# A change to a kernel

A Trainium2 kernel in raw Bass. Each change is traced through the code before it is run; then its result is given, and at the end why.

## The inputs

The reference program's inputs, by name, type and shape:

~~~text
x: float32 [2, 2048, 512]
ctx_1024: float32 [2, 128, 512]
L0_xattn_Wq: float32 [512, 512]
L0_xattn_bq: float32 [512]
L0_xattn_Wk: float32 [512, 512]
L0_xattn_bk: float32 [512]
L0_xattn_Wv: float32 [512, 512]
L0_xattn_bv: float32 [512]
L0_xattn_Wo: float32 [512, 512]
L0_xattn_bo: float32 [512]
L0_ffn_router_w: float32 [16, 512]
L0_ffn_correction_bias: float32 [16]
L0_ffn_gate_w: float32 [16, 512, 128]
L0_ffn_up_w: float32 [16, 512, 128]
L0_ffn_down_w: float32 [16, 128, 512]
L0_ffn_shared_gate_w: float32 [1024, 512]
L0_ffn_shared_up_w: float32 [1024, 512]
L0_ffn_shared_down_w: float32 [512, 1024]
~~~

## The kernel

This version passes the check below. Parts that the changes do not touch are left out, as marked.

~~~python
from contextlib import ExitStack
import numpy as np
import concourse.bass as bass
from concourse import mybir
F32 = mybir.dt.float32
F16 = mybir.dt.float16
ALU = mybir.AluOpType
ACT = mybir.ActivationFunctionType
AX_X = mybir.AxisListType.X
P = 128
B, L, D = 2, 2048, 512
M = 128
TOP_K = int(2 * np.log(L))
E, H = 16, 128
# ... lines 15 to 17 left out
KC = D // P
S = B * L
T = S // P
TB = 4
NB = S // (P * TB)
BLK = P * TB
NA = L // P
PTW = M + L + M
EARLY = L - BLK
STEPS = (((0, L // 2), (L // 2, EARLY)), ((0, EARLY),))
# ... lines 28 to 37 left out
HALF = NB // B
# ... lines 39 to 48 left out
LAST = range(FIRST * SH, S // BLK * SH)
OLD = (6, 7, 7)
OUT_AT, IN_AT, QUARTER_AT = (10, 16, 22, 28), (36, 42, 48, 54), (60, 68, 76, 84)
OLD_IN = {-1: (0, 1), 0: (2, 3), 1: (4, 5), 2: (6, 7), 7: (8, 9), 9: (10, 11), 11: (12, 13), 12: (14, 15), 16: (16, 17), 18: (18, 19)}
X1_IN = {4: (24, 25), 5: (26, 27), 13: (28, 29), 14: (30, 31)}
# ... lines 54 to 59 stand in the diff
ROUND = 12582912.0
GONE = -3.0e38
C_ID, C_ONES, C_J0, C_J1, C_IS, C_T = 0, 128, 132, 260, 388, 516
C_END = C_T + NA * P
R_EXP, R_BLK, R_TRI = 0, E, E + COLUMNS
R_END = R_TRI + P
def constants():
# ... lines 67 to 69 left out
    c[:, C_ONES:C_ONES + 4] = [1, 1, 1, -1]
# ... lines 71 to 78 left out
    for a in range(NA):
# ... lines 80 to 87 left out
        self.engine, self.semaphore, self.count = engine, semaphore, 0
# ... lines 89 to 96 left out
def build(nc, x, ctxT, wk, wqT, wv, wo, biases, bo, cb, routerT, gu_w, dn_w, const, const_r, out):
    with ExitStack() as ctx:
        def sem(name):
            return ctx.enter_context(nc.semaphore(name))
        KB = 1024
# ... lines 102 to 113 left out
        wk_sb, wq_sb = view(0, [KC, D]), view(8 * KB, [KC, D])
        wv_sb, wo_sb = view(16 * KB, [KC, D]), view(24 * KB, [KC, D])
        ctx_sb = view(32 * KB, [KC, B * M])
        kT, vT = view(36 * KB, [KC, B * M]), view(40 * KB, [KC, B * M])
# ... lines 118 to 123 left out
        skew_c = [view(o + 80 * KB, [L]), view(o + 88 * KB, [L])]
        skew_d = [view(o + 88 * KB, [L]), view(24 * KB, [L])]
# ... lines 126 to 129 left out
        vo = view(o1 + 10368, [B, D])
# ... lines 131 to 138 left out
        pt = [view(o2, [PTW]), view(o1, [PTW])]
        c_sb, c_t = view(o2 + 9216, [C_T]), view(o2 + 16 * KB, [NA * P])
# ... lines 141 to 187 left out
        bias_sb = little(3 * KC)
        bqk = little(B)
# ... lines 190 to 199 left out
        var8, std8, rstd8, nmr8 = ([by_block[:, (2 + i) * NB + q, :] for q in range(NB)] for i in range(4))
        mv = little(TB * 2).rearrange("p (t s) -> p t s", t=TB)
        var_eps, std, rstd = (little(TB) for _ in range(3))
        sums = little(2 * NA).rearrange("p (v a) -> p v a", v=2)
        mirrored = little(2 * (NA + 1)).rearrange("p (v a) -> p v a", v=2)
        even_s = little(NA)
        even_w = little(2 * NA)
# ... lines 207 to 210 left out
        ones_row, spare, inv_b = row_of.bitcast(F32), little(1), little(B)
# ... lines 212 to 221 left out
        bank = [ctx.enter_context(nc.psum_tensor(f"bank{i}", [P, 512], F32)) for i in range(8)]
        bank16 = [bk[:, :].bitcast(F16) for bk in bank]
        pt_dram = nc.dram_tensor("pt_dram", [B, P, PTW], F32)
        g_dram = nc.dram_tensor("g_dram", [B, M + L], F32)
# ... lines 226 to 246 left out
        def skewed(b, start, pitch, first, end):
            return bass.AP(pt_dram, b * P * PTW + start + first, [[pitch, P], [1, end - first]])
        s_const, s_tables, s_kw2 = sem("identity_in"), sem("tables_in"), sem("wk_in_2")
        s_kw, s_qw, s_vw, s_ow = (sem(n) for n in ("wk_in", "wq_in", "wv_in", "wo_in"))
        s_x = [sem(f"x_in{q}") for q in range(NB)]
        s_misc = sem("router_in")
        s_mm, s_mm_sb = sem("projection_done"), sem("projection_saved")
        s_var, s_std, s_xn = sem("var_ready"), sem("std_ready"), sem("xn_ready")
        s_nmr, s_xna = sem("shift_ready"), sem("xn_ready_by_act")
        s_tp, s_tp_sb = sem("transposed"), sem("transposes_saved")
        s_pt, s_pt_sb = sem("pt_done"), sem("pt_saved")
        s_ptw = [sem(f"pt_written{b}") for b in range(B)]
        s_sk, s_sk2 = ([sem(f"skew_{part}_in{b}") for b in range(B)] for part in ("early", "late"))
        s_u, s_u_sb = sem("sums_done"), sem("sums_saved")
        s_ev, s_ev_sb = sem("even_done"), sem("even_saved")
        s_mT, s_mT_sb = sem("mean_done"), sem("mean_saved")
        s_cand, s_cand_in = sem("candidates_ready"), sem("candidates_in")
        s_best, s_exp = sem("best_ready"), sem("exp_done")
        s_list, s_list_in, s_tile_exp = sem("chosen_ready_by_tile"), sem("chosen_in_by_tile"), sem("tile_exp_done")
        s_total, s_inv = sem("total_spread"), sem("total_inverted")
        s_g, s_gw = sem("g_ready"), sem("g_written")
        s_xbo, s_warm = sem("x_plus_bo"), sem("zeros_ready")
        s_st = [sem("circulant_in0"), sem("circulant_in1")]
        s_at, s_x1, s_bn = sem("attention_done"), sem("x1_ready"), sem("bn_stats_done")
# ... lines 271 to 310 left out
        for k, olds in enumerate(OLD):
            turns += [(FIRST + k, (FIRST + k) * TB + t) for t in range(TB)]
            turns += [(FIRST + k, m) for m in range(sum(OLD[:k]), sum(OLD[:k + 1]))]
        of_block = [[n for n, (k, m) in enumerate(turns) if k == FIRST + b] for b in range(len(OLD))]
# ... lines 315 to 328 left out
        def _(sp):
            def x_in(q):
                sp.dma_start(x_sb[:, TB * q:TB * q + TB, :], x_rows[q]).then_inc(s_x[q], 16)
            sp.dma_start(bias_sb, biases).then_inc(s_kw, 16)
            sp.dma_start(ctx_sb, ctxT).then_inc(s_kw, 16)
            sp.dma_start(wk_sb[:, 0:KC // 2, :], wk[:, 0:KC // 2, :]).then_inc(s_kw, 16)
            sp.dma_start(wk_sb[:, KC // 2:KC, :], wk[:, KC // 2:KC, :]).then_inc(s_kw2, 16)
            x_in(0)
            sp.dma_start(wq_sb, wqT).then_inc(s_qw, 16)
            sp.dma_start(c_sb[:, 0:C_J0], const[:, 0:C_J0]).then_inc(s_const, 16)
            for q in range(1, HALF):
                x_in(q)
            sp.dma_start(c_sb[:, C_J0:C_T], const[:, C_J0:C_T]).then_inc(s_tables, 16)
            sp.dma_start(c_t, const[:, C_T:C_END]).then_inc(s_tables, 16)
            x_in(HALF)
            sp.dma_start(bo_sb, bo).then_inc(s_misc, 16)
            sp.dma_start(rt32, routerT).then_inc(s_misc, 16)
# ... lines 346 to 362 stand in the diff
                sp.dma_start(pt_dram[b][:, 0:M], pt[b][:, 0:M]).then_inc(s_ptw[b], 16)
                sp.wait_ge(s_ptw[b], 16 * (len(STEPS[b]) + 2))
                sp.dma_start(skew_c[b][:, EARLY - M:L], skewed(b, 2 * M - 1, PTW - 1, EARLY - M, L)).then_inc(s_sk2[b], 16)
                sp.dma_start(skew_d[b][:, EARLY:L], skewed(b, 1, PTW + 1, EARLY, L)).then_inc(s_sk2[b], 16)
                sp.dma_start(skew_d[b][:, 0:M], skewed(b, 1, PTW + 1, 0, M)).then_inc(s_sk2[b], 16)
            def candidates_in(b):
                sp.wait_ge(s_cand, b + 1)
                sp.dma_start(row_c[b][0:1, :].rearrange("o (a n) -> o a n", n=CW), cand[0:NA, :]).then_inc(s_cand_in, 16)
            def chosen_in(b):
                sp.wait_ge(s_list, b + 1)
                sp.dma_start(chosen_l[0:NA, :], row_l[b][0:1, :].rearrange("o (a n) -> o a n", n=CW + 1)
                             ).then_inc(s_list_in, 16)
            def delays(b):
                sp.wait_ge(s_g, b + 1)
                sp.dma_start(g_dram[b, M:M + L].rearrange("(a p) -> a p", p=P), weights[0:NA, :]).then_inc(s_gw, 16)
                sp.dma_start(g_dram[b:b + 1, 0:M], weights[NA - 1:NA, :]).then_inc(s_gw, 16)
                sp.wait_ge(s_gw, 32 * (b + 1))
            def circulant(k, j):
                sp.dma_start(st[j], bass.AP(g_dram, (k // (NB // B)) * (M + L) + k % (NB // B) * BLK + 1, [[1, P], [1, BLK]])
                             ).then_inc(s_st[j], 16)
            def x1_out(k):
                sp.wait_ge(s_x1, TB * (k + 1))
                sp.dma_start(x1_rows[k], x_sb[:, k * TB:k * TB + TB, :]).then_inc(s_x1w, 16)
            def second_norm_out(k, j):
                sp.wait_ge(*((s_hi, k) if k else (s_hi0, TB)))
                sp.dma_start(xr_rows[k][:, :, 0:D], hi16[j]).then_inc(s_xrw[j], 16)
                sp.wait_ge(*((s_lo, k) if k else (s_lo0, TB)))
                sp.dma_start(xr_rows[k][:, :, D:2 * D], lo16[j]).then_inc(s_xrw[j], 16)
            def next_circulant(k):
                sp.wait_ge(s_at, TB * (k - 1))
                circulant(k, k % 2)
            def turned(k, dst):
                sp.wait_ge(s_xrw[k % 2], 32 * (k // 2 + 1))
                return sp.dma_start_transpose(dst, xr_dram[k * BLK:(k + 1) * BLK, :])
# ... lines 397 to 399 left out
            def turned_in(k, dst):
                sp.wait_ge(s_xt, 16 * k)
                turned(k, dst).then_inc(s_xt, 16)
# ... lines 403 to 410 left out
                sp.dma_start(stage_r[j][:, 0:2 * D], item3(gu_w, SH + n)).then_inc(s_stage_r[j], 16)
                sp.dma_start(stage_r[j][:, 2 * D:3 * D], item3(dn_w, SH + n)).then_inc(s_stage_r[j], 16)
# ... lines 413 to 437 stand in the diff
            x1_out(2)
            chosen_in(1)
            delays(1)
            next_circulant(4)
            second_norm_out(2, 0)
            for_router(2)
            x1_out(3)
            next_circulant(5)
            sp.wait_ge(s_x1w, 16 * 4)
            x1_in(0)
            for n in range(3, NB):
                second_norm_out(n, n % 2)
# ... lines 450 to 454 left out
                if n + 3 < NB:
                    next_circulant(n + 3)
# ... lines 457 to 538 left out
            for n, (k, m) in enumerate(turns):
# ... lines 540 to 548 left out
        def _(pe):
            mm, turn = nc.tensor.matmul, nc.tensor.transpose
            def project(dst, lhs, rhs):
                for k in range(KC):
                    last = mm(dst, lhs(k), rhs(k), start=(k == 0), stop=(k == KC - 1))
                last.then_inc(s_mm, 1)
            def turn_first(q):
                for p, t in enumerate(ORDER):
# ... lines 557 to 567 stand in the diff
                    pe.wait_ge(s_pt_sb, q - 1)
                b = q // HALF
                for k in range(KC):
                    last = mm(bank[4 + q % 2][:, :], g_sb[:, k, b * M:b * M + M], xnT[q % 2][:, k, :],
                              start=(k == 0), stop=(k == KC - 1))
# ... lines 573 to 604 stand in the diff
                mm(e, c_sb[:, C_ID:C_ID + P], sums, start=True, stop=False)
                mm(e, c_sb[:, C_J0:C_J0 + P], mirrored[:, :, 0:NA], start=False, stop=False)
                mm(e, c_sb[:, C_J1:C_J1 + P], mirrored[:, :, 1:NA + 1], start=False, stop=True).then_inc(s_ev, 1)
            def mean_correlation(b):
                pe.wait_ge(s_ev_sb, 3 * (b + 1))
                m = bank[7][0:NA, 64:64 + P]
                mm(m, even_s, c_sb[:, C_IS:C_IS + P], start=True, stop=False)
                for a in range(NA):
                    last = mm(m, even_w[:, NA - a:2 * NA - a], c_t[:, a * P:a * P + P],
                              start=False, stop=(a == NA - 1))
                last.then_inc(s_mT, 1)
            def spread_total(b, dst):
                pe.wait_ge(s_exp, b + 1)
                mm(dst, ones_row[0:1, :], total[0:1, :], start=True, stop=True).then_inc(s_total, 1)
            def attention(n, t, b):
                mm(bank[b][:, :], st[n % 2][:, t * P:t * P + P], vo[:, n // HALF, :], start=True, stop=True
                   ).then_inc(s_at, 1)
            pe.wait_ge(s_warm, 1)
            for i in range(WARM):
                mm(bank[6][:, :], zeros[:, 0:P], zeros, start=True, stop=True)
            pe.wait_ge(s_kw, 48)
            for k in range(KC):
                if k == KC // 2:
                    pe.wait_ge(s_kw2, 16)
                for c in range(KC):
                    last = mm(bank[c][:, 0:M], wk_sb[:, k, c * P:c * P + P], column(ctx_sb, k, 0),
                              start=(k == 0), stop=(k == KC - 1))
                    if k == KC - 1:
                        last.then_inc(s_mm, 1)
            pe.wait_ge(s_mm_sb, 4)
            for k in range(KC):
                last = mm(bank[7][:, 2 * M:2 * M + 1], column(kT, k, 0), bias_sb[:, k:k + 1],
                          start=(k == 0), stop=(k == KC - 1))
            last.then_inc(s_mm, 1)
            pe.wait_ge(s_qw, 16)
            for c in range(KC):
                if c == 3:
                    pe.wait_ge(s_mm_sb, 5)
                project(bank[4 + c][:, 0:M], lambda k: wq_sb[:, k, c * P:c * P + P], lambda k: column(kT, k, 0))
            pe.wait_ge(s_const, 16)
            turn_first(0)
            pe.wait_ge(s_mm_sb, 9)
            second_k(0)
            second_k(1)
            turn_first(1)
            correlate(0)
            turn_first(2)
            correlate(1)
# ... lines 653 to 713 stand in the diff
                    for m, (xv, wp, c) in enumerate((xv, wp, c) for xv, wp in PARTS for c in range(KC)):
                        last = mm(bank[7][:, 256 + t * E:256 + t * E + E], rows[:, xv * KC + c, t * P:t * P + P],
                                  (rt_hi, rt_lo)[wp][:, c, :], start=(m == 0), stop=(m == 3 * KC - 1))
                last.then_inc(s_lg, 1)
            def shared_half(g, half):
                k, c = g // SH, g % SH
# ... lines 720 to 727 stand in the diff
                pe.wait_ge(s_shl, g + 1)
                if c == 0:
                    pe.wait_ge(s_x1s, g // SH * TB)
                for t in range(TB):
                    for n, (hv, wp) in enumerate(PARTS):
                        last = mm(bank[2 + t][:, :], s_hb[:, g % 2, hv, t * P:t * P + P], (dn_hi_s, dn_lo_s)[wp][:, c, :],
                                  start=(c == 0 and n == 0), stop=(c == SH - 1 and n == 2))
                last.then_inc(s_sd, 1)
            def places():
                pe.wait_ge(s_chosen, 1)
                mm(bank[6][:, :], tri16, chosen, start=True, stop=False)
                for t in range(T - 1, 1, -1):
                    mm(bank[6][:, t * E:T * E], ones16, chosen[:, 0:(T - t) * E], start=False, stop=False,
                       skip_group_check=True)
                mm(bank[6][:, :], ones16, chosen_after[:, 0:T * E], start=False, stop=True)
                for t in range(T):
                    last = mm(bank[7][:, 0:E], ones16, chosen[:, t * E:t * E + E], start=(t == 0), stop=(t == T - 1))
                last.then_inc(s_rank, 1)
            def tokens(tiles):
                for t in range(*tiles):
                    pe.wait_ge(s_hot, t + 1)
                    for i in range(TOP_E):
                        last = mm(bank[6][:, 0:COLUMNS], hot_row[t % 4][:, i, :], hot_blk[t % 4][:, i, :],
                                  start=(t == i == 0), stop=(t == T - 1 and i == TOP_E - 1))
                    last.then_inc(s_hot_used, 1)
            def next_attention(n, t):
                if t == 0:
                    pe.wait_ge(s_st[n % 2], 16 * (n // 2 + 1))
                pe.wait_ge(s_x1, n * TB + t)
                attention(n, t, 6)
            for g in range(FIRST * SH):
# ... lines 759 to 777 left out
                    places()
                if g:
# ... lines 780 to 789 stand in the diff
                if g:
                    shared_down(g - 1)
# ... lines 792 to 795 left out
                if g == 4:
                    pe.wait_ge(s_lgs, 2)
                    spread_total(1, bank[7][:, 200:201])
                if g in ROUTE:
# ... lines 800 to 803 left out
                    if n == 2:
                        pe.wait_ge(s_inv, 2)
# ... lines 806 to 823 left out
            def gate_up(s, e):
# ... lines 825 to 835 left out
                for n, (xv, wp, kc) in enumerate((xv, wp, kc) for xv, wp in PARTS for kc in range(KC)):
                    last = mm(bank[2 + j][:, 0:2 * H], rows[:, xv * KC + kc, :],
# ... lines 838 to 914 left out
        def _(act):
            A = nc.scalar.activation
            def save_pt(q):
                b, n = q // HALF, q % HALF
                act.wait_ge(s_pt, q + 1)
                src, bias = bank[4 + q % 2], bqk[:, b:b + 1]
                if n == 0:
                    A(pt[b][:, M + L:PTW], src[:, 0:M], ACT.Identity, bias=bias)
                if n == 3:
                    A(pt[b][:, 0:M], src[:, BLK - M:BLK], ACT.Identity, bias=bias)
                A(pt[b][:, M + n * BLK:M + (n + 1) * BLK], src[:, :], ACT.Identity, bias=bias).then_inc(s_pt_sb, 1)
            def first_std(q):
                act.wait_ge(s_var, q + 1)
                A(std8[q], var8[q], ACT.Sqrt).then_inc(s_std, 1)
            def normalise(q):
                act.wait_ge(s_nmr, q + 1)
                for t in (2, 3):
                    if q:
                        act.wait_ge(s_tp, (q - 1) * TB + TURN_AT[t] + 1)
                    A(xn[:, t, :], x_sb[:, q * TB + t, :], ACT.Identity, bias=nmr8[q][:, t:t + 1],
                      scale=rstd8[q][:, t:t + 1]).then_inc(s_xna, 1)
            def save_turned(q):
                if q >= 2:
                    act.wait_ge(s_pt, q - 1)
                for p, t in enumerate(ORDER):
                    act.wait_ge(s_tp, q * TB + p + 1)
                    A(xnT[q % 2][:, :, t * P:t * P + P], bank[t][:, :].rearrange("p (k n) -> p k n", k=KC), ACT.Copy
                      ).then_inc(s_tp_sb, 1)
            def save_columns(dst, c, b, src, bias):
                if bias is None:
                    op = A(dst[:, c, b * M:b * M + M], src, ACT.Copy)
                else:
                    op = A(dst[:, c, b * M:b * M + M], src, ACT.Identity, bias=bias_sb[:, bias * KC + c:bias * KC + c + 1])
                op.then_inc(s_mm_sb, 1)
            act.wait_ge(s_warm, 1)
            A(spare, zeros[:, 0:1], ACT.Sqrt)
            for c in range(KC):
                act.wait_ge(s_mm, c + 1)
                save_columns(kT, c, 0, bank[c][:, 0:M], 1)
            act.wait_ge(s_mm, 5)
            A(bqk[:, 0:1], bank[7][:, 2 * M:2 * M + 1], ACT.Copy).then_inc(s_mm_sb, 1)
            first_std(0)
            normalise(0)
            for c in range(KC):
                act.wait_ge(s_mm, 5 + c + 1)
                save_columns(g_sb, c, 0, bank[4 + c][:, 0:M], None)
            for q in range(1, HALF):
                first_std(q)
                save_turned(q - 1)
                normalise(q)
                if q >= 2:
                    save_pt(q - 2)
            save_turned(3)
            save_pt(2)
            first_std(4)
            normalise(4)
            save_pt(3)
            act.wait_ge(s_mm, 13)
# ... lines 973 to 987 stand in the diff
                    act.wait_ge(s_total, b)
                A(top_e[0:1, :], best[0:1, :], ACT.Exp, bias=negmax[0:1, :], accum_out=total[0:1, :]).then_inc(s_exp, 1)
            def tile_exp(b):
                act.wait_ge(s_list_in, 16 * (b + 1))
                if b:
                    act.wait_ge(s_gw, 32 * b)
                act.wait_ge(s_mT_sb, b + 1)
# ... lines 995 to 1009 stand in the diff
            def second_hi(k, j):
                act.wait_ge(s_xn2, TB * k)
                if k >= 2:
                    act.wait_ge(s_xrw[j], 32 * (k // 2))
                A(hi16[j], xn, ACT.Copy).then_inc(s_hi, 1)
            def save_logits(k):
                act.wait_ge(s_lg, k + 1)
                dst = early if k < 2 else scores
                A(dst[:, k * TB * E:k * TB * E + TB * E], bank[7][:, 256:256 + TB * E], ACT.Copy).then_inc(s_lgs, 1)
            def shared_weights_hi(n):
                j = stage_of(n)
                act.wait_ge(s_stage[j], 32 * (n // 2 % 2 + 1))
                if n == 0:
                    act.wait_ge(s_mm, 28)
                    act.wait_ge(s_lo0, TB)
                if n == 4:
                    act.wait_ge(s_u, 2)
# ... lines 1027 to 1035 stand in the diff
            act.wait_ge(s_sk[0], 64)
            act.wait_ge(s_sk2[0], 48)
# ... lines 1038 to 1052 stand in the diff
            def silu(g):
                act.wait_ge(s_sg, g + 1)
                act.wait_ge(s_sh32, g)
                A(s_silu, bank[0][:, :], ACT.Silu, scale=1.0 / WS).then_inc(s_ss, 1)
            def h_hi(g):
# ... lines 1058 to 1060 left out
                A(s_hb[:, g % 2, 0, :], s_h, ACT.Copy).then_inc(s_shh, 1)
            def routed_weights_hi(n):
                w = stage_r[n % 2]
                act.wait_ge(s_stage_r[n % 2], 32 * (n // 2 + 1))
                A(gu_hi_r[:, n, :], w[:, 0:2 * D], ACT.Copy, scale=WS)
                A(dn_hi_r[:, n, :], w[:, 2 * D:3 * D], ACT.Copy, scale=WS).then_inc(s_wrd_r, 1)
                act.wait_ge(s_wrd_r, n + 1)
                A(w, w, ACT.Copy, scale=WS).then_inc(s_whi_r, 1)
            converted = 0
            for g in range(FIRST * SH):
                if g - 1 in ROUTE:
                    save_logits(ROUTE[g - 1])
                if g == 3:
                    tile_exp(1)
                if g in NORM and g:
                    second_hi(NORM[g], NORM[g] % 2)
                if g == 0:
                    act.wait_ge(s_ptw[1], 48)
                silu(g)
                if g == 0:
                    second_hi(1, 1)
                if g - 1 in ATTEND:
                    second_std(ATTEND[g - 1])
                h_hi(g)
                if g == 2 * SH:
                    for src in (early, scores[:, 2 * TB * E:]):
                        at_col = 0 if src is early else 2 * TB * E
                        act.wait_ge(s_lgs, NB)
                        A(scores[:, at_col:at_col + src.shape[1]], src, ACT.Sigmoid, scale=1.0 / WS).then_inc(s_sig, 1)
# ... lines 1090 to 1101 left out
            def silu_hi(s, n):
# ... lines 1103 to 1106 left out
                A(r_silu[:, j, :], bank[2 + j][:, 0:P], ACT.Silu, scale=1.0 / WS).then_inc(s_rs, 1)
# ... lines 1108 to 1110 left out
                A(r_hb[:, j, 0, :], r_h[:, j, :], ACT.Copy).then_inc(s_rhh, 1)
            def save_y(s, n, before):
# ... lines 1113 to 1115 left out
                A(y_sb[n % 4], bank[6 + n % 2][:, :], ACT.Copy, scale=1.0 / WS).then_inc(s_ye, 1)
# ... lines 1117 to 1131 left out
            for n in LAST:
                act.wait_ge(s_sg, n + 1)
                act.wait_ge(s_sh32, n)
                A(s_silu, bank[GATE_UP[n % 2][0]][:, :], ACT.Silu, scale=1.0 / WS).then_inc(s_ss, 1)
                h_hi(n)
        @block.vector
        def _(dve):
            link = Links(dve, s_dve)
            V = nc.vector
            def save_sums(b):
                dve.wait_ge(s_u, b + 1)
                u = bank[4 if b else 6][:, 0:2 * NA].rearrange("p (a v) -> p v a", v=2)
                V.tensor_copy(sums, u).then_inc(s_u_sb, 1)
                V.tensor_copy(mirrored[:, :, 0:1], u[:, :, 0:1]).then_inc(s_u_sb, 1)
                V.tensor_copy(mirrored[:, :, 1:NA + 1], u[:, :, ::-1]).then_inc(s_u_sb, 1)
            def save_even(b):
                dve.wait_ge(s_ev, b + 1)
                V.tensor_copy(even_s, bank[7][:, 0:NA]).then_inc(s_ev_sb, 1)
                V.tensor_copy(even_w[:, 0:NA], bank[7][:, NA:2 * NA]).then_inc(s_ev_sb, 1)
                V.tensor_copy(even_w[:, NA:2 * NA], bank[7][:, NA:2 * NA]).then_inc(s_ev_sb, 1)
            def save_mean(b):
# ... lines 1153 to 1155 left out
                V.tensor_copy(meanT[0:NA, :], bank[7][0:NA, 64:64 + P]).then_inc(s_mT_sb, 1)
            def best_of_tiles(b):
                m, k = meanT[0:NA, :], masked[0:NA, :]
# ... lines 1159 to 1161 left out
                link.done(V.max(cand[0:NA, 0:8], m))
                link.done(V.match_replace(k, cand[0:NA, 0:8], m, GONE))
                V.max(cand[0:NA, 8:16], k).then_inc(s_cand, 1)
            def best_of_all(b):
# ... lines 1166 to 1177 left out
                link.start(V.tensor_scalar(l3[:, :, CW:CW + 1], best[0:1, 0:1].unsqueeze(1).broadcast_to([1, NA, 1]),
# ... lines 1179 to 1183 left out
            def tile_weights(b):
                m, k, w = meanT[0:NA, :], masked[0:NA, :], weights[0:NA, :]
                dve.wait_ge(s_list_in, 16 * (b + 1))
                link.done(V.match_replace(k, chosen_l[0:NA, 0:8], m, GONE))
                link.done(V.match_replace(k, chosen_l[0:NA, 8:16], k, GONE))
                dve.wait_ge(s_tile_exp, b + 1)
# ... lines 1190 to 1200 stand in the diff
                link.wait()
                V.tensor_scalar(var8[q], mv8[q][:, :, 1], EPS, None, ALU.add).then_inc(s_var, 1)
            def normalise(q):
                m, r = mv8[q], rstd8[q]
                dve.wait_ge(s_std, q + 1)
                link.done(V.reciprocal(r, std8[q]))
                V.scalar_tensor_tensor(nmr8[q], m[:, :, 0], -1.0, r, ALU.mult, ALU.mult).then_inc(s_nmr, 1)
                for t in (0, 1):
                    if q:
                        dve.wait_ge(s_tp, (q - 1) * TB + TURN_AT[t] + 1)
                    V.tensor_scalar(xn[:, t, :], x_sb[:, q * TB + t, :], m[:, t, 0:1], r[:, t:t + 1],
                                    ALU.subtract, ALU.mult).then_inc(s_xn, 1)
            V.memset(zeros, 0.0).then_inc(s_warm, 1)
            for q in range(HALF):
                moments(q)
                normalise(q)
            for q in (4, 5):
                moments(q)
            normalise(4)
# ... lines 1220 to 1224 left out
            V.tensor_copy(id16, c_sb[:, C_ID:C_ID + P]).then_inc(s_rt, 1)
            V.tensor_copy(tri16, cr_sb[:, R_TRI:R_TRI + P])
            V.memset(chosen_after[:, 0:E], 0.0)
            V.tensor_copy(places16, cr_sb[:, R_BLK:R_BLK + COLUMNS])
            V.memset(ones_row[0:1, :], 1.0)
# ... lines 1230 to 1244 stand in the diff
                dve.wait_ge(s_at, m + 1)
                dve.wait_ge(s_xbo, m + 1)
                V.scalar_tensor_tensor(xr, bank[b][:, :], inv_b[:, n // HALF:n // HALF + 1], xr, ALU.mult, ALU.add
                                       ).then_inc(s_x1, 1)
                settled(dve)
                dve.wait_ge(s_x1, m + 1)
                V.bn_stats(stats[:, t, :], xr).then_inc(s_bn, 1)
# ... lines 1252 to 1258 left out
            def second_normalise(n):
                dst, s_done = (xn, s_xn2) if n else (xn_b0, s_xn0)
                dve.wait_ge(s_std2, n + 1)
                V.reciprocal(rstd, std).then_inc(s_rstd, 1)
                dve.wait_ge(s_rstd, n + 1)
                if n == 0:
                    dve.wait_ge(s_mm, 18)
# ... lines 1266 to 1270 left out
                for t in range(TB):
                    V.tensor_scalar(dst[:, t, :], x_sb[:, n * TB + t, :], mv[:, t, 0:1], rstd[:, t:t + 1],
# ... lines 1273 to 1288 left out
            def shared_weights_lo(n):
# ... lines 1290 to 1293 left out
                V.scalar_tensor_tensor(gu_lo_s[:, n, :], stage_gu[j], WS, gu_hi_s[:, n, :], ALU.mult, ALU.subtract)
                V.scalar_tensor_tensor(dn_lo_s[:, n, :], stage_dn[j], WS, dn_hi_s[:, n, :], ALU.mult, ALU.subtract
# ... lines 1296 to 1315 stand in the diff
            shared_weights_lo(2)
            def chunk(g):
# ... lines 1318 to 1321 left out
                if g == 5:
                    invert_total(1)
                    dve.wait_ge(s_inv, 2)
                if g == 3:
                    tile_weights(1)
                if g in ATTEND:
                    x1_tile(ATTEND[g], 0, 6)
                    x1_tile(ATTEND[g], 1, 6)
                if g - 1 in ATTEND:
                    x1_tile(ATTEND[g - 1], 2, 6)
# ... lines 1332 to 1334 left out
                    x1_tile(ATTEND[g - 1], 3, 6)
# ... lines 1336 to 1347 left out
            def tiles(v, n=E):
# ... lines 1349 to 1354 left out
            link.done(V.tensor_tensor(tiles(biased), tiles(scores), cb_sb.unsqueeze(1).broadcast_to([P, T, E]), ALU.add))
# ... lines 1356 to 1369 left out
            gs, rank, beats = tiles(m1, GROUPS), tiles(m2, GROUPS), tiles(m3, GROUPS)
# ... lines 1371 to 1419 left out
            src, dst = first_a, first_b
            for d in (1, 2, 4, 8):
                link.start(V.tensor_copy(dst[:, 0:d], src[:, 0:d]))
                link.done(V.tensor_tensor(dst[:, d:E], src[:, d:E], src[:, 0:E - d], ALU.add))
                src, dst = dst, src
# ... lines 1425 to 1550 left out
        def _(pool):
            pool.iota(token_int, pattern=[[P, T]], base=0, channel_multiplier=1).then_inc(s_ids, 1)
            pool.wait_ge(s_misc, 64)
            def add_bo(q):
                pool.wait_ge(s_xn, 2 * (q + 1))
                pool.wait_ge(s_xna, 2 * (q + 1))
                for t in range(TB):
                    xq = x_sb[:, q * TB + t, :]
                    pool.tensor_tensor(xq, xq, bo_sb, ALU.add).then_inc(s_xbo, 1)
# ... lines 1560 to 1569 left out
            for q in range(4):
                add_bo(q)
            pool.wait_ge(s_mm, 18)
            pool.wait_ge(s_st[0], 16)
            for n in range(2):
# ... lines 1575 to 1585 stand in the diff
            for n in range(4, 6):
                shared_weights_in(n)
# ... lines 1588 to 1607 left out
            def gather(s, r, at, dst, done, following):
# ... lines 1609 to 1611 left out
                pool.indirect_dma_start(
                    out=dst, out_offset=None, in_=xr_dram[:, :],
# ... lines 1614 to 1616 left out
            def gather_known(at):
                s = order[at]
                if s % 4 == 3:
                    dst, done = xd[s // 4 % 2], s_xd[s // 4 % 2]
# ... lines 1621 to 1624 left out
                else:
                    dst, done = xg[:, s % 4, :], s_xg[s % 4]
                    if s >= 4:
                        pool.wait_ge(s_tx, on_tensor(s) - 2)
                gather(s, at % 8, at, dst, done, order[at + 1] if at + 1 < BLOCKS else None)
# ... lines 1630 to 1632 left out
            with pool.Fori(1, LOOPED + 1) as i:
                for r, n in enumerate(IN_EIGHT):
                    if n % 4 == 3:
                        dst, done = xd[n // 4], s_xd[n // 4]
                        pool.wait_ge(s_dt[n // 4], 16 * i)
                    else:
                        dst, done = xg[:, n % 4, :], s_xg[n % 4]
# ... lines 1640 to 1694 left out
~~~

## The check

Each version is built for the chip and then run in the instruction-level simulator with its race detector on. The run must end, and the outputs must be finite and agree with the reference within bounds. A version can fail by a data race, a semaphore race, a deadlock, NaN or inf, wrong values, a read of memory that it has not written, or a refusal by the build. The simulator fills memory that was never written with NaN and refuses most reads of bytes that still belong to an earlier tile.

## Change 1, to the kernel above

~~~diff
--- before.py
+++ after.py
@@ -54,6 +54,8 @@
 TURN_IN = (3, 6, 8, 10)
 TURNS_AT = (0, 1, 1, 2, *(1, 2) * 8, 1, 1, 1, 1)
 RING = 4
+SUM_AT = {**{(0, 0, 2 * i + 3): i for i in range(1, 5)}, **{(0, 1, 2 * i - 9): i for i in range(5, 11)},
+          (1, 0, 1): 0, **{(1, 0, 2 * i - 19): i for i in range(11, NA)}}
 WEIGHTS = {0: (3, 4), 1: (5,), 4: (6,), 5: (7,)}
 WARM = 6
 ID_MID = S / 2.0
@@ -346,17 +348,14 @@
             sp.dma_start(cb_sb, cb).then_inc(s_misc, 16)
             sp.dma_start(cr_sb, const_r).then_inc(s_misc, 16)
             x_in(HALF + 1)
-            def skew_early(b):
-                for n, (lo, hi) in enumerate(STEPS[b]):
-                    sp.wait_ge(s_pt_sb, 4 * b + hi // BLK)
-                    sp.dma_start(pt_dram[b][:, M + lo:M + hi], pt[b][:, M + lo:M + hi]).then_inc(s_ptw[b], 16)
-                    sp.wait_ge(s_ptw[b], 16 * (n + 1))
-                    if b:
-                        sp.wait_ge(s_u, b)
-                        sp.wait_ge(s_mm, 28)
-                    sp.dma_start(skew_c[b][:, max(lo - M, 0):hi - M], skewed(b, 2 * M - 1, PTW - 1, max(lo - M, 0), hi - M)
-                                 ).then_inc(s_sk[b], 16)
-                    sp.dma_start(skew_d[b][:, max(lo, M):hi], skewed(b, 1, PTW + 1, max(lo, M), hi)).then_inc(s_sk[b], 16)
+            def skew_early(n):
+                lo, hi = STEPS[0][n]
+                sp.wait_ge(s_pt_sb, hi // BLK)
+                sp.dma_start(pt_dram[0][:, M + lo:M + hi], pt[0][:, M + lo:M + hi]).then_inc(s_ptw[0], 16)
+                sp.wait_ge(s_ptw[0], 16 * (n + 1))
+                sp.dma_start(skew_c[0][:, max(lo - M, 0):hi - M], skewed(0, 2 * M - 1, PTW - 1, max(lo - M, 0), hi - M)
+                             ).then_inc(s_sk[0], 16)
+                sp.dma_start(skew_d[0][:, max(lo, M):hi], skewed(0, 1, PTW + 1, max(lo, M), hi)).then_inc(s_sk[0], 16)
             def skew_late(b):
                 sp.wait_ge(s_pt_sb, 4 * (b + 1))
                 sp.dma_start(pt_dram[b][:, M + EARLY:PTW], pt[b][:, M + EARLY:PTW]).then_inc(s_ptw[b], 16)
@@ -413,25 +412,27 @@
             def item3(d, i):
                 return d[bass.ds(i, 1)].rearrange("a p n -> (a p) n")
             skew_early(0)
+            skew_early(1)
             skew_late(0)
             sp.dma_start(wv_sb, wv).then_inc(s_vw, 16)
+            x_in(6)
             sp.dma_start(wo_sb, wo).then_inc(s_ow, 16)
-            for q in (6, 7):
-                x_in(q)
+            x_in(7)
             candidates_in(0)
             chosen_in(0)
             delays(0)
             for k in range(2):
                 circulant(k, k)
             second_norm_out(0, 0)
+            sp.wait_ge(s_pt_sb, 7)
+            sp.dma_start(pt_dram[1][:, M:M + EARLY], pt[1][:, M:M + EARLY]).then_inc(s_ptw[1], 16)
             turned_in(0, xtb_c[:, 0, :, :])
             next_circulant(2)
+            skew_late(1)
+            next_circulant(3)
+            second_norm_out(1, 1)
             x1_out(0)
-            skew_early(1)
-            next_circulant(3)
-            skew_late(1)
             x1_out(1)
-            second_norm_out(1, 1)
             sp.wait_ge(s_u, B)
             turned_in(1, xtb_c[:, 1, :, :])
             candidates_in(1)
@@ -557,11 +558,11 @@
                     pe.wait_ge(*((s_xn, 2 * q + t + 1) if t < 2 else (s_xna, 2 * q + t - 1)))
                     if q:
                         pe.wait_ge(s_tp_sb, (q - 1) * TB + p + 1)
-                    if q == 4:
-                        pe.wait_ge(s_mm_sb, 14)
                     for k in range(KC):
                         last = turn(bank[t][:, k * P:k * P + P], xn[:, t, k * P:k * P + P], c_sb[:, C_ID:C_ID + P])
                     last.then_inc(s_tp, 1)
+                    if q == HALF:
+                        skewed_sum(0, STEPS[0][1][0] // P - 1 + p)
             def correlate(q):
                 pe.wait_ge(s_tp_sb, q * TB + TB)
                 if q >= 2:
@@ -573,32 +574,26 @@
                 last.then_inc(s_pt, 1)
             def column(v, k, b):
                 return v[:, k, b * M:b * M + M]
-            def skewed_sums(b, dst, tiles):
-                for a in tiles:
-                    mm(dst[:, 2 * a:2 * a + 2], skew_c[b][:, a * P:a * P + P], c_sb[:, C_ONES:C_ONES + 2],
-                       start=True, stop=False)
-                    last = mm(dst[:, 2 * a:2 * a + 2], skew_d[b][:, a * P:a * P + P],
-                              c_sb[:, C_ONES + 2:C_ONES + 4], start=False, stop=True)
-                return last
+            SUMS = (bank[6][:, 0:2 * NA], bank[4][:, 0:2 * NA])
+            def skewed_sum(b, a):
+                dst = SUMS[b][:, 2 * a:2 * a + 2]
+                mm(dst, skew_c[b][:, a * P:a * P + P], c_sb[:, C_ONES:C_ONES + 2], start=True, stop=False)
+                return mm(dst, skew_d[b][:, a * P:a * P + P], c_sb[:, C_ONES + 2:C_ONES + 4], start=False, stop=True)
+            def project_and_sum(dst, lhs, rhs, tiles):
+                for k in range(KC):
+                    last = mm(dst, lhs(k), rhs(k), start=(k == 0), stop=(k == KC - 1))
+                    if k < len(tiles):
+                        summed = skewed_sum(0, tiles[k])
+                last.then_inc(s_mm, 1)
+                return summed
             def second_k(c):
                 project(bank[7][:, c * M:c * M + M], lambda k: wk_sb[:, k, c * P:c * P + P], lambda k: column(ctx_sb, k, 1))
             def second_g(c):
                 project(bank[4][:, c * M:c * M + M], lambda k: wq_sb[:, k, c * P:c * P + P], lambda k: column(kT, k, 1))
-            def value(b, dst):
-                for c in range(KC):
-                    project(dst[:, c * M:c * M + M], lambda k: wv_sb[:, k, c * P:c * P + P], lambda k: column(ctx_sb, k, b))
+            def value_part(b, dst, c):
+                project(dst[:, c * M:c * M + M], lambda k: wv_sb[:, k, c * P:c * P + P], lambda k: column(ctx_sb, k, b))
             def value_out(b, dst):
                 project(dst[:, :], lambda k: column(vT, k, b), lambda k: wo_sb[:, k, :])
-            SUMS = (bank[6][:, 0:2 * NA], bank[4][:, 0:2 * NA])
-            def sums_early(b, n):
-                lo, hi = STEPS[b][n]
-                pe.wait_ge(s_sk[b], 32 * (n + 1))
-                if b:
-                    pe.wait_ge(s_pt_sb, 7)
-                skewed_sums(b, SUMS[b], range(max(lo // P - 1, 1), hi // P - 1))
-            def sums_late(b):
-                pe.wait_ge(s_sk2[b], 48)
-                skewed_sums(b, SUMS[b], [0, *range(EARLY // P - 1, NA)]).then_inc(s_u, 1)
             def even_parts(b):
                 pe.wait_ge(s_u_sb, 3 * (b + 1))
                 e = bank[7][:, 0:2 * NA].rearrange("p (v a) -> p v a", v=2)
@@ -653,61 +648,71 @@
             turn_first(3)
             correlate(2)
             correlate(3)
-            sums_early(0, 0)
-            second_k(2)
-            second_k(3)
-            sums_early(0, 1)
+            pe.wait_ge(s_sk[0], 32)
+            for c in (2, 3):
+                project_and_sum(bank[7][:, c * M:c * M + M], lambda k: wk_sb[:, k, c * P:c * P + P],
+                                lambda k: column(ctx_sb, k, 1), range(3 * c - 5, 3 * c - 2))
+            pe.wait_ge(s_sk[0], 64)
+            turn_first(4)
             pe.wait_ge(s_mm_sb, 13)
             for k in range(KC):
-                last = mm(bank[0][:, 0:1], column(kT, k, 1), bias_sb[:, k:k + 1], start=(k == 0), stop=(k == KC - 1))
+                last = mm(bank[7][:, 0:1], column(kT, k, 1), bias_sb[:, k:k + 1], start=(k == 0), stop=(k == KC - 1))
             last.then_inc(s_mm, 1)
             pe.wait_ge(s_pt_sb, 3)
             second_g(0)
             second_g(1)
-            sums_late(0)
-            second_g(2)
+            pe.wait_ge(s_sk2[0], 48)
+            for c, tiles in ((2, (0, 11, 12)), (3, (13, 14, 15))):
+                summed = project_and_sum(bank[4][:, c * M:c * M + M], lambda k: wq_sb[:, k, c * P:c * P + P],
+                                         lambda k: column(kT, k, 1), tiles)
+            summed.then_inc(s_u, 1)
+            pe.wait_ge(s_vw, 16)
+            pe.wait_ge(s_pt_sb, 4)
+            value_part(0, bank[5], 0)
             pe.wait_ge(s_tables, 32)
+            pe.wait_ge(s_mm_sb, 14)
             even_parts(0)
-            second_g(3)
+            value_part(0, bank[5], 1)
             mean_correlation(0)
-            turn_first(4)
-            pe.wait_ge(s_vw, 16)
-            value(0, bank[6])
+            value_part(0, bank[5], 2)
+            value_part(0, bank[5], 3)
             pe.wait_ge(s_mm_sb, 18)
             correlate(4)
+            turn_first(5)
             pe.wait_ge(s_ow, 16)
             pe.wait_ge(s_mm_sb, 22)
             pe.wait_ge(s_mT_sb, 1)
             value_out(0, bank[7])
-            pe.wait_ge(s_pt_sb, 4)
-            spread_total(0, bank[5][:, 0:1])
+            spread_total(0, bank[6][:, 0:1])
+            correlate(5)
             pe.wait_ge(s_mm_sb, 23)
             pe.wait_ge(s_st[0], 16)
-            for t, b in enumerate((6, 7, 5, 4)):
-                if b == 5:
-                    pe.wait_ge(s_inv, 1)
+            for t, b in enumerate((7, 4, 6, 5)):
                 if b == 4:
                     pe.wait_ge(s_pt_sb, 5)
+                if b == 6:
+                    pe.wait_ge(s_inv, 1)
+                if b == 5:
+                    pe.wait_ge(s_pt_sb, 6)
                 attention(0, t, b)
-            turn_first(5)
-            pe.wait_ge(s_x1, 1)
-            value(1, bank[6])
+            turn_first(6)
             pe.wait_ge(s_x1, 3)
-            correlate(5)
+            for c in range(KC):
+                value_part(1, bank[6], c)
+            pe.wait_ge(s_st[1], 16)
+            attention(1, 0, 7)
+            pe.wait_ge(s_x1, 4)
             pe.wait_ge(s_mm_sb, 27)
-            value_out(1, bank[7])
-            turn_first(6)
-            pe.wait_ge(s_mm_sb, 28)
-            pe.wait_ge(s_st[1], 16)
-            for t in (0, 1):
-                attention(1, t, 6 + t)
-            pe.wait_ge(s_x1, 4)
+            value_out(1, bank[5])
             correlate(6)
             turn_first(7)
-            for t in (2, 3):
-                pe.wait_ge(s_x1, TB + t - 1)
-                attention(1, t, 4 + t)
+            pe.wait_ge(s_x1, TB + 1)
+            attention(1, 1, 7)
+            pe.wait_ge(s_mm_sb, 28)
             correlate(7)
+            attention(1, 2, 6)
+            pe.wait_ge(s_x1, TB + 2)
+            attention(1, 3, 7)
             pe.wait_ge(s_rt, 3)
             def logits(n, rows):
                 for t in range(TB):
@@ -720,8 +725,17 @@
                 xt = (xtb_c if k < WITH else xtb_p)[:, k % 2, :, :]
                 for n, (xv, wp, kc) in enumerate((xv, wp, kc) for xv, wp in PARTS for kc in range(KC)):
                     at = kc * 2 * H + half * H
+                    if g == half == 0 and n == 4:
+                        pe.wait_ge(s_sk[1], 32)
+                        pe.wait_ge(s_pt_sb, 7)
+                    if g == 1 and half == n == 0:
+                        pe.wait_ge(s_sk2[1], 48)
                     last = mm(bank[half][:, :], (gu_hi_s, gu_lo_s)[wp][:, c, at:at + H], xt[:, xv * KC + kc, :],
                               start=(n == 0), stop=(n == 3 * KC - 1))
+                    if (g, half, n) in SUM_AT:
+                        summed = skewed_sum(1, SUM_AT[g, half, n])
+                        if SUM_AT[g, half, n] == NA - 1:
+                            summed.then_inc(s_u, 1)
                 last.then_inc((s_sg, s_su)[half], 1)
             def shared_down(g):
                 c = g % SH
@@ -780,10 +794,8 @@
                     pe.wait_ge(s_sh32, g)
                 shared_half(g, 1)
                 if g == 0:
-                    sums_early(1, 0)
                     pe.wait_ge(s_x1, 2 * TB)
                     logits(0, xtb_c[:, 0, :, :])
-                    sums_late(1)
                 if g == 1:
                     pe.wait_ge(s_lgs, 1)
                     even_parts(1)
@@ -973,15 +985,16 @@
             for c in range(KC):
                 save_columns(kT, c, 1, bank[7][:, c * M:c * M + M], 1)
             first_std(5)
-            act.wait_ge(s_std, 6)
-            A(spare, std8[5][:, 0:1], ACT.Exp)
+            save_turned(4)
             act.wait_ge(s_mm, 14)
-            A(bqk[:, 1:2], bank[0][:, 0:1], ACT.Copy).then_inc(s_mm_sb, 1)
+            A(bqk[:, 1:2], bank[7][:, 0:1], ACT.Copy).then_inc(s_mm_sb, 1)
+            normalise(5)
             act.wait_ge(s_mm, 18)
             for c in range(KC):
                 save_columns(g_sb, c, 1, bank[4][:, c * M:c * M + M], None)
-            save_turned(4)
-            normalise(5)
+            first_std(6)
+            act.wait_ge(s_std, 7)
+            A(spare, std8[6][:, 0:1], ACT.Exp)
             def best_exp(b):
                 act.wait_ge(s_best, b + 1)
                 if b:
@@ -995,15 +1008,17 @@
                 A(weights[0:NA, :], meanT[0:NA, :], ACT.Exp, bias=chosen_l[0:NA, CW:CW + 1]).then_inc(s_tile_exp, 1)
             act.wait_ge(s_mm, 22)
             for c in range(KC):
-                save_columns(vT, c, 0, bank[6][:, c * M:c * M + M], 2)
+                save_columns(vT, c, 0, bank[5][:, c * M:c * M + M], 2)
             best_exp(0)
             save_pt(4)
+            save_turned(5)
             tile_exp(0)
             act.wait_ge(s_mm, 23)
             A(vo[:, 0, :], bank[7][:, :], ACT.Copy).then_inc(s_mm_sb, 1)
+            normalise(6)
+            save_pt(5)
             A(spare, std8[0][:, 0:1], ACT.Sqrt)
-            for q in (6, 7):
-                first_std(q)
+            first_std(7)
             def second_std(k):
                 act.wait_ge(s_var2, k + 1)
                 A(std, var_eps, ACT.Sqrt).then_inc(s_std2, 1)
@@ -1027,9 +1042,9 @@
                     act.wait_ge(s_wlo, 4)
                 A(gu_hi_s[:, n, :], stage_gu[j], ACT.Copy, scale=WS)
                 A(dn_hi_s[:, n, :], stage_dn[j], ACT.Copy, scale=WS).then_inc(s_whi, 1)
-            save_turned(5)
+            save_turned(6)
             second_std(0)
-            normalise(6)
+            normalise(7)
             act.wait_ge(s_mm, 27)
             for c in range(KC):
                 save_columns(vT, c, 1, bank[6][:, c * M:c * M + M], 2)
@@ -1038,15 +1053,12 @@
             for t in range(TB):
                 act.wait_ge(s_xn0, t + 1)
                 A(hi16[0][:, t, :], xn_b0[:, t, :], ACT.Copy).then_inc(s_hi0, 1)
-            save_pt(5)
             act.wait_ge(s_mm, 28)
-            A(vo[:, 1, :], bank[7][:, :], ACT.Copy).then_inc(s_mm_sb, 1)
-            save_turned(6)
+            A(vo[:, 1, :], bank[5][:, :], ACT.Copy).then_inc(s_mm_sb, 1)
             shared_weights_hi(0)
-            normalise(7)
             save_pt(6)
+            save_turned(7)
             shared_weights_hi(1)
-            save_turned(7)
             save_pt(7)
             second_std(1)
             shared_weights_hi(2)
@@ -1190,11 +1202,13 @@
                 V.scalar_tensor_tensor(w, k, GONE, w, ALU.is_le, ALU.mult).then_inc(s_g, 1)
             def invert_total(b):
                 dve.wait_ge(s_total, b + 1)
-                V.reciprocal(inv_b[:, b:b + 1], bank[5][:, 0:1] if b == 0 else bank[7][:, 200:201]).then_inc(s_inv, 1)
-            def moments(q):
+                V.reciprocal(inv_b[:, b:b + 1], bank[6][:, 0:1] if b == 0 else bank[7][:, 200:201]).then_inc(s_inv, 1)
+            def stats_of(q, tiles):
                 dve.wait_ge(s_x[q], 16)
-                for t in range(TB):
+                for t in tiles:
                     link.start(V.bn_stats(stats[:, t, :], x_sb[:, q * TB + t, :]))
+            def moments(q, tiles=range(TB)):
+                stats_of(q, tiles)
                 link.wait()
                 for t in range(TB):
                     link.start(V.bn_aggr(mv8[q][:, t, :], stats[:, t, :]))
@@ -1230,15 +1244,17 @@
             dve.wait_ge(s_ids, 1)
             V.tensor_scalar(token_id, token_int, -ID_MID, None, ALU.add)
             V.memset(ones16, 1.0).then_inc(s_rt, 1)
+            normalise(5)
             save_sums(0)
             save_even(0)
+            moments(6)
             save_mean(0)
             best_of_tiles(0)
-            normalise(5)
+            stats_of(7, (0, 1))
             best_of_all(0)
+            moments(7, (2, 3))
             tile_weights(0)
-            for q in (6, 7):
-                moments(q)
+            normalise(6)
             def x1_tile(n, t, b):
                 m = n * TB + t
                 xr = x_sb[:, m, :]
@@ -1296,20 +1312,18 @@
                                        ).then_inc(s_wlo, 1)
             invert_total(0)
             dve.wait_ge(s_inv, 1)
-            for t, b in enumerate((6, 7, 5, 4)):
+            for t, b in enumerate((7, 4, 6, 5)):
                 x1_tile(0, t, b)
             x1_moments(0)
-            normalise(6)
+            normalise(7)
             second_normalise(0)
             for t in range(TB):
                 dve.wait_ge(s_hi0, t + 1)
                 V.tensor_tensor(lo16[0][:, t, :], xn_b0[:, t, :], hi16[0][:, t, :], ALU.subtract).then_inc(s_lo0, 1)
-            normalise(7)
-            for t in (0, 1):
-                x1_tile(1, t, 6 + t)
+            x1_tile(1, 0, 7)
             shared_weights_lo(0)
-            for t in (2, 3):
-                x1_tile(1, t, 4 + t)
+            for t, b in ((1, 7), (2, 6), (3, 7)):
+                x1_tile(1, t, b)
             x1_moments(1)
             shared_weights_lo(1)
             second_normalise(1)
@@ -1575,11 +1589,16 @@
                 shared_weights_in(n)
             add_bo(4)
             pool.wait_ge(s_lo0, TB)
-            for q in (5, 6):
-                add_bo(q)
+            add_bo(5)
+            pool.wait_ge(s_ptw[1], 16)
+            pool.wait_ge(s_u, 1)
+            pool.wait_ge(s_mm, 28)
+            pool.dma_start(skew_c[1][:, 0:EARLY - M], skewed(1, 2 * M - 1, PTW - 1, 0, EARLY - M)).then_inc(s_sk[1], 16)
+            pool.dma_start(skew_d[1][:, M:EARLY], skewed(1, 1, PTW + 1, M, EARLY)).then_inc(s_sk[1], 16)
             pool.wait_ge(s_wlo, 1)
             shared_weights_in(2)
-            add_bo(7)
+            for q in (6, 7):
+                add_bo(q)
             pool.wait_ge(s_wlo, 2)
             shared_weights_in(3)
             pool.wait_ge(s_pt, NB)
~~~

### Trace

1. Hunks in order.
- SUM_AT: new map of (g, half, n) to a tile of batch 1.
- SP: `skew_early(n)` now serves batch 0 only. Batch 1's early pt write stays on SP and its two skew loads go to Pool (s_ptw[1], s_sk[1], skew_c[1], skew_d[1]). The order of x_in, circulants, skew_late and x1_out changes.
- PE: the batch 0 sums (bank 6) interleave with projections and `turn_first(4)`. bqk moves from bank 0 to 7, value(0) from 6 to 5, spread_total(0) from 5 to 6, value_out(1) from 7 to 5. The attention banks change. The batch 1 sums (bank 4) go inside `shared_half`.
- ACT, DVE: the same order of banks; normalise, save and moments move earlier.
- Pool: waits, two DMAs, add_bo(6) moved.

2. Do all tiles get summed, with loaded columns? EARLY = 1536 and the steps are (0,1024), (1024,1536). After s_sk[0]=32, skew_c holds columns 0:896 and skew_d 128:1024. `range(3*c-5, 3*c-2)` gives 1..3 and 4..6, ending at column 896. After 64, `turn_first(4)` adds 1024//128-1+p = 7..10; c reaches 1408 and d 1536. After s_sk2[0]=48 come 0, 11, 12 and 13, 14, 15. All 16 appear once. `summed` is tile 15, and matmuls complete in program order, so s_u covers all of them.

3. SUM_AT for batch 1: (0,0,5..11) gives tiles 1..4, (0,1,1..11) gives 5..10, (1,0,1) gives 0 and (1,0,3..11) gives 11..15. The chain has n = 0..11, so all are reached. Tiles 1..10 follow `pe.wait_ge(s_sk[1], 32)` at n=4, the rest follow `s_sk2[1], 48`. Tile 15 posts s_u.

4. Does interleaving break accumulation? The Trainium skill's PSUM page says a start clears the has_written bits of its whole bank. The pairs are in bank 6 while projections are in 7 or 4 and the transposes in 0..3; batch 1 pairs are in bank 4 while the halves use 0 and 1. Each start/stop pair finishes before the next start in its bank. No open group is cleared.

5. s_mm recount: 4, 5, 9, second_k 10..13, bqk 14, second_g 15..18, value 19..22, value_out 23, 24..27, 28. s_mm_sb: 4, 5, 9, 13, 14, 18, 22, 23, 27, 28 in ACT's new order. Every wait agrees.

6. Bank 7: bqk follows s_mm_sb 13 (kT saved); even_parts follows 14; mean_correlation follows s_ev_sb; value_out(0) follows s_mT_sb 1; attention(0,0) follows 23. Bank 5: value_part(0) follows s_pt_sb 4, correlate(5) follows s_mm_sb 22, attention follows s_pt_sb 6, value_out(1) follows s_x1 4, correlate(7) follows 28. Bank 4: second_g follows s_pt_sb 3, correlate(4) follows 18, attention follows s_pt_sb 5, correlate(6) follows s_x1 4, sums follow s_pt_sb 7.

7. Bank 6: sums are read by DVE before even_parts (s_u_sb 3), so spread_total is later; attention follows s_inv 1; value(1) follows s_x1 3, which is the third tile, bank 6; attention(1,2) follows s_mm_sb 27. Attention(1,0) in bank 7 follows s_x1 3, and (1,1), (1,3) follow s_x1 5 and 6. DVE uses (7,4,6,5), then 7, 7, 6, 7, as PE does. Bank 4 is next written by shared_down(0), after even_parts(1) has waited for s_u_sb 6.

8. `turn_first(4)` lost its wait for s_mm_sb 14. That wait protected bank 0 from the bqk read; bqk no longer uses bank 0, so the removal is sound.

9. DVE: `stats_of(7, (0, 1))`, then best_of_all, then tiles 2 and 3, then `link.wait()` before bn_aggr. moments(6) has finished its bn_aggr by its own `link.wait()`. best_of_all's printed lines do not write stats; the rest of it is left out.

10. ACT/DVE cycles? first_std(6) waits for moments(6), which follows save_even(0), which needs s_mm_sb 14, posted earlier on ACT. DVE normalise(6) needs turn_first(5), and that needs normalise(5), already done. first_std(7) needs moments(7), which precedes tile_weights(0). ACT normalise(7) needs DVE normalise(7), which needs turn_first(6), issued after attention(0). No circle.

11. SP blocking: it waits for s_pt_sb 7 before turned_in(0). save_pt(6) needs correlate(6) and shared_weights_hi(0). correlate(6) needs st[1] (already issued), s_x1 4 and 27. Nothing needed is later on SP. skew_late(1) waits for s_pt_sb 8; PE reaches correlate(7) after attention(1,1), which also uses st[1].

12. Later SP blocking: second_norm_out(1) needs second_hi(1), which follows silu(0). silu(0) needs the first half, which needs s_sk[1] from Pool. Pool needs s_ptw[1], s_u 1 and s_mm 28, all earlier. `sp.wait_ge(s_u, B)` is met inside g=1 half 0, before the wait `pe.wait_ge(s_sh32, g)` for half 1. The DVE and ACT chunk lines that meet it are partly left out; no circle shows.

13. Overwrites: skew_c[1] lies on skew_d[0] and skew_d[1] on wo_sb. Pool keeps `s_u, 1` and `s_mm, 28`. skew_late(1) on SP no longer has these waits before it. Is it ordered? s_pt_sb 8 is posted after ACT has waited for s_mm 28, and value_out(1) follows the sums on PE. Closed by `act.wait_ge(s_mm, 28)` ahead of save_pt(7).

14. DRAM ranges: Pool's skew_c read spans pt columns 128 to EARLY+126, its skew_d read 129 to EARLY+127. The SP write covers 128 to EARLY+127. skew_late writes disjoint columns.

15. Semaphore race on s_ptw[1]? Pool waits for 16. SP issues that write, then skew_late(1) adds 32 more without first waiting for 16. The old code had `sp.wait_ge(s_ptw[b], 16 * (n + 1))` between them, and s_pt_sb 8 does not depend on Pool having passed. The Trainium skill's DMA page warns that two DMAs in flight on one semaphore can fill a count early. So in silicon terms the order is not proved. Does the checker object? Evidence: the version that passes has PE wait for s_sk[0] at 32 while SP, gated only by s_ptw[0] and s_pt_sb, issues two more DMAs on s_sk[0], on the same queue. The check accepted that shape, so the simulator appears to take increments from one queue in order. This stays the main doubt.

16. s_sk[1] has one incrementing queue (Pool) and a full count of 32; s_ptw[1] totals 48, which skew_late and ACT expect. The Pool DMAs are plain DRAM-to-SBUF copies, legal there.

17. Weighing: counts, banks, tiles and overlays close. The riskiest new access is Pool's skew load, ordered by `pool.wait_ge(s_ptw[1], 16)`, with its overwrites closed by `s_u, 1` and `s_mm, 28`. If anything fails, the semaphore race of step 15 is likeliest; the accepted s_sk[0] pattern makes that less likely than a pass. The forecast is a pass.

Verdict before the run: it passes the check (chance of passing: 62 in 100).

### Result

The version failed with a semaphore race.

~~~text
SemaphoreRace: SP (I-113) increments semaphore 128:pt_written1 from 16 to 32 and is not ordered after Pool (I-21564)'s wait for it >= 16, which can be met by SP (I-106) (incremented it to 16) and also by this update: on hardware the wait may pass after either.
~~~

## Trying a fix

Step 15 found it: SP's I-106 is the early pt write that takes s_ptw[1] to 16, Pool's I-21564 the wait for 16, and I-113 the first write of `skew_late(1)`, 16 to 32. SP must see 16 before adding more; a wait before `skew_late(1)` supplies that.

~~~diff
--- before.py
+++ after.py
@@ -429,4 +429,5 @@
             turned_in(0, xtb_c[:, 0, :, :])
             next_circulant(2)
+            sp.wait_ge(s_ptw[1], 16)
             skew_late(1)
             next_circulant(3)
~~~

With the wait, the increments to 32 and 48 are ordered after the one that Pool's wait counts, so that wait has a single source. SP waits only for a DMA it has already issued, so no circle arises, and the total stays 48. s_sk[1] and s_sk2[1] are awaited only at their full counts, 32 and 48. The remaining risk is a later fault, hidden so far, in the batch 1 sums or the left-out chunk lines; a pass is likelier. Chance of passing: 77 in 100.

The patched version passed the check.

The pass confirms that one wait on SP removes the reported race and that nothing hidden behind it fails the check; the patched version was not run on a chip. It cures the fault: both later increments now follow the increment that Pool's wait counts. It gives up only SP's freedom to run on past `next_circulant(2)` before the early write has landed. All the other hunks stay.

## Why change 1 failed

An increment that a wait for at least a count did not count is safe when it is ordered after that wait, or after the increments that the wait counted; the message reports that the first of these orders is missing. Before the change SP's own `sp.wait_ge(s_ptw[b], 16 * (n + 1))` protected these lines. A chip could be harmed: by the Trainium skill's DMA page a later DMA's per-engine increments can fill a count before the earlier data has landed, so Pool could read stale `pt_dram`.

The trace in hindsight. Step 15 found the fault and then dismissed it. It cited the DMA page's warning and set it aside because "the check accepted that shape" for `s_sk[0]`, assuming that increments from one queue count as ordered. The message refutes this here: both increments are SP's. Why `s_sk[0]` was accepted is not shown, so that acceptance could not close a missing edge. The printed code answered the question: between the early write and the first write of `skew_late(1)`, SP waits on `s_xt`, `s_xrw`, `s_at` and `s_pt_sb`, none of which follows Pool's wait or the landing of the early write. The patched version adds the second of these orders. Step 17 then called the access "ordered by `pool.wait_ge(s_ptw[1], 16)`", although that was the wait in doubt.

To carry over. For a wait that counts only some of a semaphore's increments, as when a wait on a DMA semaphore moves from the issuing engine to another engine, check that each increment that it does not count is ordered after the wait or after the increments that it counts; otherwise keep a wait on the issuing engine, or give that DMA its own semaphore. A similar accepted pattern elsewhere does not supply the missing order.
